# A change to a kernel

A Trainium2 kernel in raw Bass. Each change is traced through the code before it is run; then its result is given, and at the end why.

## The inputs

From the reference program:

~~~python
kernel_name = 'mk_seq_postln_d2_jaxref_r8_9fff14'
~~~

The reference program's inputs, by name, type and shape:

~~~text
L0_attn_q: float32 [2, 1024, 128]
L0_attn_Wq: float32 [128, 128]
L0_attn_Wk: float32 [128, 128]
L0_attn_Wv: float32 [128, 128]
L0_attn_Wo: float32 [128, 128]
L0_attn_gamma: float32 [16]
L0_ffn_gate_w: float32 [64, 128]
L0_ffn_gate_bias: float32 [64]
L0_ffn_Wg: float32 [64, 88, 128]
L0_ffn_Wu: float32 [64, 88, 128]
L0_ffn_Wd: float32 [64, 128, 88]
L0_ffn_Sg: float32 [176, 128]
L0_ffn_Su: float32 [176, 128]
L0_ffn_Sd: float32 [128, 176]
L1_attn_W_q: float32 [128, 128]
L1_attn_W_k: float32 [128, 128]
L1_attn_W_v: float32 [128, 128]
L1_attn_W_o: float32 [128, 128]
L1_attn_W_down_kv: float32 [128, 32]
L1_attn_W_up_k: float32 [32, 128]
L1_attn_W_up_v: float32 [32, 128]
L1_ffn_Wfc_s: float32 [128, 512]
L1_ffn_bfc_s: float32 [512]
L1_ffn_Wproj_s: float32 [512, 128]
L1_ffn_bproj_s: float32 [128]
L1_ffn_Wr: float32 [128, 8]
L1_ffn_Wfc: float32 [8, 128, 512]
L1_ffn_bfc: float32 [8, 512]
L1_ffn_Wproj: float32 [8, 512, 128]
L1_ffn_bproj: float32 [8, 128]
~~~

## The kernel

This version passes the check below. Parts that the changes do not touch are left out, as marked.

~~~python
from contextlib import ExitStack
import numpy as np
import concourse.bass as bass
from concourse import mybir
F32 = mybir.dt.float32
F32R = mybir.dt.float32r
BF16 = mybir.dt.bfloat16
ALU = mybir.AluOpType
ACT = mybir.ActivationFunctionType
AX = mybir.AxisListType
B, S, E = 2, 1024, 128
TOK = B * S
P = 128
H, HD = 16, 8
HQ = 4
NQUAD = H // HQ
NIT = B * NQUAD
HP = P // HQ
KB = S // P
GW = 512
NG = TOK // GW
NPART = 3
PAIRS = NPART * NPART * HD
# ... lines 24 to 32 left out
DL = 32
# ... lines 34 to 36 left out
class Sems:
    def __init__(self, nc, ctx):
        self.nc, self.ctx = nc, ctx
    def __call__(self, name):
        return self.ctx.enter_context(self.nc.semaphore(name))
# ... lines 42 to 44 left out
def sbuf(nc, ctx):
    return lambda name, shape, dt: ctx.enter_context(nc.sbuf_tensor(name, shape, dt))
def psum(nc, ctx):
    return lambda name, width=GW: ctx.enter_context(nc.psum_tensor(name, [P, width], F32))
def project_l0(nc, X, wq, wk, headsel, QS, KS, QN, KN):
    ROWS = 32
    with ExitStack() as ctx:
        sb, pb, sem = sbuf(nc, ctx), psum(nc, ctx), Sems(nc, ctx)
# ... lines 53 to 56 left out
        rest = sb("p0_rest", [P, 2, TOK], F32)
        part = sb("p0_part", [P, 2, NPART, TOK], BF16)
# ... lines 59 to 61 left out
        (loaded, proj_ready, squared, k2_done, norm_ready, part1, rest_done, part2, part3, norm_step, norm3, stored) = (
            sem(f"p0_{n}") for n in ("loaded", "proj_ready", "squared", "k2_done", "norm_ready", "part1", "rest_done",
                                     "part2", "part3", "norm_step", "norm3", "stored"))
# ... lines 65 to 141 left out
def pieces(a, b, cut=GW):
# ... lines 143 to 146 left out
def attention_l0(nc, x_dram, wv, gamma, QS, KS, QN, KN, OC, kept, load_ahead):
    NT = len(TILES0)
    RING, LAG = 3, 2
# ... lines 150 to 152 left out
    with ExitStack() as ctx:
        sb, pb, sem = sbuf(nc, ctx), psum(nc, ctx), Sems(nc, ctx)
        QP = [sb(f"a0_QP{s}", [P, HQ, S], BF16) for s in range(2)]
        KP = [sb(f"a0_KP{s}", [P, HQ, S], BF16) for s in range(2)]
        XB = [sb(f"a0_XB{s}", [P, S], F32) for s in range(2)]
        WV = [sb(f"a0_WV{s}", [P, P], F32) for s in range(2)]
        V = [sb(f"a0_V{s}", [P, S], F32) for s in range(2)]
        PR = [sb(f"a0_PR{T}", [P, HQ, S], F32) for T in range(NT)]
        OALL = sb("a0_OALL", [P, NIT, S], F32)
        gam, ng, lo, hi = (sb(f"a0_{n}", [P, H], F32) for n in ("gam", "ng", "lo", "hi"))
        ring = [pb(f"a0_ring{r}", S) for r in range(RING)]
        OUT = pb("a0_OUT", S)
# ... lines 165 to 167 left out
        ring_filled, ring_read, clamped, masked, pv_done, out_read = (
# ... lines 169 to 176 left out
        with nc.Block() as block:
# ... lines 178 to 210 left out
            def _(pool):
                set_slot(pool, nc.gpsimd, 1)
                def mask(it, T, s):
                    for j in range(HQ):
                        pool.wait_ge(clamped, it * (NT * HQ) + (T * HQ + j + 1))
                        pool.nop(nofuse=True)
                        for kb, c0, n in TILES0[T]:
                            d = PR[T][:, j, c0 + n - P:c0 + n]
                            last = nc.gpsimd.affine_select(out=d, in_=d, compare_op=ALU.is_gt, fill=0.0, base=0,
# ... lines 220 to 226 left out
            def _(pe):
                def values(it, k, s):
                    pe.wait_ge(pack_loaded[s], k * LOADS + LOADS)
                    if not isinstance(it, int) or it > 0:
                        pe.wait_ge(ring_read, it * STEPS - RING + 1)
                    for kb in range(KB):
                        last = nc.tensor.matmul(ring[0][:, kb * P:(kb + 1) * P], XB[s][:, kb * P:(kb + 1) * P],
                                                WV[s][:], start=True, stop=True)
                    last.then_inc(ring_filled, 1)
                def scores(it, T, j, s):
# ... lines 237 to 239 left out
                    for kb, c0, w in TILES0[T]:
                        for a, b in pieces(c0, c0 + w):
                            last = nc.tensor.matmul(ring[n % RING][:, a:b], KP[s][:, j, kb * P:(kb + 1) * P],
                                                    QP[s][:, j, a - c0:b - c0], start=True, stop=True)
                    last.then_inc(ring_filled, 1)
                def weigh(it, T, s, quarter):
# ... lines 246 to 250 left out
                    for kb, c0, w in TILES0[T]:
                        for a, b in pieces(0, w, GW // 2):
                            at, done = done, done + b - a
                            if at // (GW // 2) != quarter:
                                continue
                            for j in range(HQ):
                                rows = slice(j * HP, (j + 1) * HP)
                                last = nc.tensor.matmul(OUT[rows, a:b], V[s][:, kb * P + j * HP:kb * P + (j + 1) * HP],
# ... lines 259 to 342 left out
def add_and_norm(nc, name, X, Y, consts, signals, turn, W=None, OC=None, ready=None, out=None, load_ahead=None):
    mean_of = consts["mean_of"]
    TG = GW // P
    with ExitStack() as ctx:
        sb, pb, sem = sbuf(nc, ctx), psum(nc, ctx), Sems(nc, ctx)
        base = turn * NG
        C = [sb(f"{name}_C{g}", [P, GW], F32) for g in range(NG)]
        Q = [sb(f"{name}_Q{g}", [P, GW], F32) for g in range(NG)]
# ... lines 351 to 359 left out
        if out is not None:
            stored = sem(f"{name}_stored")
        def grp(t, g):
            return t[:, g * GW:(g + 1) * GW]
        with nc.Block() as block:
# ... lines 365 to 374 left out
            def _(pe):
                def spread_inverse(g):
                    pe.wait_ge(inv, base + g + 1)
                    for t in range(TG):
                        last = nc.tensor.matmul(scale[g][:, t * P:(t + 1) * P], inv_of[:, g, t:t + 1].to_broadcast([P, P]),
# ... lines 380 to 390 left out
                for g in range(NG):
                    pe.wait_ge(squared, base + g + 1)
                    for t in range(TG):
                        last = nc.tensor.matmul(scale[g][:, t:t + 1], Q[g][:, t * P:(t + 1) * P], mean_of[:, 0:1],
# ... lines 395 to 434 left out
NT_TOK = TOK // P
def route_l0(nc, X, gate_w, gate_bias, earlier, consts, routing):
    with ExitStack() as ctx:
        sb, pb, sem = sbuf(nc, ctx), psum(nc, ctx), Sems(nc, ctx)
        W = sb("r0_W", [P, NE0], F32)
# ... lines 440 to 450 left out
        psL = pb("r0_psL", NT_TOK * NE0)
        psT = [pb(f"r0_psT{g}") for g in range(NG)]
        loaded, logits, scored, step, turned, copied, kept, stored = (
            sem(f"r0_{n}") for n in ("loaded", "logits", "scored", "step", "turned", "copied", "kept", "stored"))
        with nc.Block() as block:
# ... lines 456 to 465 left out
            def _(pe):
                pe.wait_ge(loaded, 48)
                for t in range(NT_TOK):
                    last = nc.tensor.matmul(psL[:, t * NE0:(t + 1) * NE0], X[:, t * P:(t + 1) * P], W[:],
# ... lines 470 to 472 left out
                for t in range(NT_TOK):
                    last = nc.tensor.transpose(psT[t // 4][0:NE0, (t % 4) * P:(t % 4 + 1) * P], rw[:, t], consts["ident"][:])
# ... lines 475 to 527 left out
def experts_l0(nc, X, Y, routing, w_chunks):
    NW = 3
    NH = 4
# ... lines 531 to 543 left out
    with ExitStack() as ctx:
        sb, pb, sem = sbuf(nc, ctx), psum(nc, ctx), Sems(nc, ctx)
        XH, XL = sb("e0_XH", [P, TOK], F32R), sb("e0_XL", [P, TOK], F32R)
        RAW = [sb(f"e0_RAW{s}", [P, 3, P], F32) for s in range(NW)]
# ... lines 548 to 551 left out
        T = [sb(f"e0_T{s}", [P, GW], F32) for s in range(2)]
# ... lines 553 to 558 left out
        x_split = sem("x_split")
        w_loaded = [sem(f"w_loaded{s}") for s in range(NW)]
        w_split = [sem(f"w_split{s}") for s in range(NW)]
        route_loaded = [sem(f"route_loaded{s}") for s in range(NW)]
        gate_ready, up_ready, silu_done, mul_done, h_ready, high_done, low_dve, low_pool, down_done, y_done = (
            sem(n) for n in ("gate_ready", "up_ready", "silu_done", "mul_done", "h_ready",
# ... lines 565 to 567 left out
        with nc.Block() as block:
# ... lines 569 to 587 left out
            def _(pool):
                def split(c):
# ... lines 590 to 595 left out
                    nc.gpsimd.tensor_tensor(WL[s][:], RAW[s][:], WH[s][:].bitcast(F32), ALU.subtract).then_inc(w_split[s], 1)
# ... lines 597 to 608 left out
            def _(pe):
# ... lines 610 to 613 left out
                def down(n):
# ... lines 615 to 619 left out
                    for i, (w, h) in enumerate(((WH, HH), (WL, HH), (WH, HL))):
                        last = nc.tensor.matmul(acc[g][:], w[s][:, 2, :], h[n % NH][:], start=(n < NG and i == 0), stop=True,
                                                skip_group_check=True)
                    last.then_inc(down_done, 1)
# ... lines 624 to 639 left out
            def _(act):
# ... lines 641 to 645 left out
                def high(n):
# ... lines 647 to 649 left out
                    nc.scalar.activation(HH[n % NH][:], HT[n % NH][:], ACT.Copy).then_inc(high_done, 1)
# ... lines 651 to 656 left out
            def _(dve):
                nc.vector.tensor_copy(XH[:], X[:]).then_inc(x_split, 1)
                dve.wait_ge(x_split, 1)
                nc.vector.tensor_tensor(XL[:], X[:], XH[:].bitcast(F32), ALU.subtract).then_inc(x_split, 1)
# ... lines 661 to 672 left out
                for n in range(N):
# ... lines 674 to 676 left out
                    if n < NSH:
# ... lines 678 to 683 left out
                        continue
                    nc.vector.tensor_tensor(T[n % 2][:], SG[n % 2][:], psU[n % 2][:], ALU.mult).then_inc(mul_done, 1)
                    low(n - 1)
                    dve.wait_ge(mul_done, n + 1)
                    h_free(n)
                    if g == 0:
                        dve.wait_ge(route_loaded[c % NW], route_count(c))
                    nc.vector.tensor_tensor(HT[n % NH][:], T[n % 2][:], ROUTE[c % NW][:, grp(g)], ALU.mult).then_inc(h_ready, 1)
                low(N - 1)
                dve.wait_ge(down_done, N)
# ... lines 694 to 722 stand in the diff
                def store(g, w, i, done):
                    sp.dma_start((QS if w < 2 else KS)[:, w % 2, i, :, grp(g)], part(g, w, i)).then_inc(done, 16)
                for g in range(2):
                    for w in range(NV):
                        for i, written in enumerate((part1, part2)):
# ... lines 728 to 739 stand in the diff
                def first(g):
                    xg = X[:, grp(g)]
                    if g >= 2:
                        pe.wait_ge(kv_read, g - 1)
                    nc.tensor.matmul(psKV[g % 2][:], W["wk"][:], xg, start=True, stop=False)
                    nc.tensor.matmul(psKV[g % 2][:], W["wv"][:], xg, start=False, stop=True).then_inc(kv_ready, 1)
# ... lines 746 to 760 stand in the diff
                    pe.wait_ge(kv_read, g + 1)
# ... lines 762 to 777 stand in the diff
                    act.wait_ge(kv_ready, g + 1)
                    nc.scalar.activation(kv[:, grp(g)], psKV[g % 2][:], ACT.Copy).then_inc(kv_read, 1)
                def copy_lat(g):
                    act.wait_ge(lat_ready, g + 1)
                    nc.scalar.activation(lat[0:DL, grp(g)], psL[0:DL, :], ACT.Copy).then_inc(lat_read, 1)
                def first_part(g, w):
                    act.wait_ge(val_done, g * NV + w + 1)
                    nc.scalar.activation(part(g, w, 0), val[:, w, g % 2], ACT.Copy).then_inc(part1, 1)
                def second_part(g, w):
                    act.wait_ge(rest_done, g * NV + w + 1)
                    nc.scalar.activation(part(g, w, 1), rest[:, w, g % 2], ACT.Copy).then_inc(part2, 1)
                copy_kv(0)
                for g in range(NG):
                    if g == 0:
                        first_part(g, 0)
                        copy_lat(g)
                    else:
# ... lines 795 to 820 stand in the diff
                    for w in range(NV + 1):
                        if w < NV:
                            if w % 2 == 0:
                                dve.wait_ge(k_ready if w else q_ready, g + 1)
                            src = (psQ if w < 2 else psK)[g % 2]
                            nc.vector.tensor_tensor(val[:, w, g % 2], src[:], DEC[:, w, pos], ALU.mult).then_inc(val_done, 1)
                        if w:
                            dve.wait_ge(part1, g * NV + w)
                            if g >= 2:
# ... lines 830 to 850 stand in the diff
GROUPS = (0, 2, 1, 3)
TILES_BY = (2, 4, 6, 8, 10, 12, 13, 15, 16)
DIRECT = NHALF - 3
SC = GW // HD
MAX_ORDER = (0, 2, 1, 3)
def ahead_l1_attention(nc, ctx, a):
    sb, sem = sbuf(nc, ctx), Sems(nc, ctx)
# ... lines 858 to 864 stand in the diff
    for n, w in t["W"].items():
        sp.dma_start(w[:], a[n]).then_inc(t["loaded"], 16)
    sp.dma_start(t["WV"][:], a["upv"]).then_inc(t["loaded"], 16)
    sp.dma_start(t["DEC"][:], a["decays"].partition_broadcast(P)).then_inc(t["dec_loaded"], 16)
    sp.dma_start(t["COR"][:], a["correct"]).then_inc(t["cor_loaded"], 16)
    sp.dma_start(t["ID"][:], a["ident16"]).then_inc(t["cor_loaded"], 16)
class MaxPacks:
    Q_LOADS, K_LOADS = 8 * 16, 12 * 16
    def __init__(self, nc, ctx, QS, KS):
        sb, sem = sbuf(nc, ctx), Sems(nc, ctx)
        self.QS, self.KS = QS, KS
        self.Q = [sb(f"a1_QM{s}", [P, 2, 2, S], BF16) for s in range(2)]
        self.K = [sb(f"a1_KM{s}", [P, 2, 2, GW], BF16) for s in range(2)]
        self.q_loaded = [sem(f"qm_loaded{s}") for s in range(2)]
        self.k_loaded = [sem(f"km_loaded{s}") for s in range(2)]
    def load_q(self, eng, it):
        b, q, s = it // NQUAD, it % NQUAD, it % 2
        for g in GROUPS:
            heads = slice(q * HQ + g // 2 * 2, q * HQ + g // 2 * 2 + 2)
            for r in range(2):
                rows = slice(g * MROWS + r, (g + 1) * MROWS, 2)
                eng.dma_start(self.Q[s][rows].rearrange("r h a t -> r (h a) t"), self.QS[heads, :, 0:2, :, b * S:(b + 1) * S].rearrange("h a i d t -> (i d) (h a) t"))\
                    .then_inc(self.q_loaded[s], 16)
    def load_k(self, eng, it):
        b, q, s = it // NQUAD, it % NQUAD, it % 2
        for g in GROUPS:
            heads = slice(q * HQ + g // 2 * 2, q * HQ + g // 2 * 2 + 2)
            tok = slice(b * S + g % 2 * GW, b * S + (g % 2 + 1) * GW)
            r0 = g * MROWS
            eng.dma_start(self.K[s][r0:r0 + MROWS:2].rearrange("r h a t -> r (h a) t"), self.KS[heads, :, 0:2, :, tok].rearrange("h a i d t -> (i d) (h a) t"))\
                .then_inc(self.k_loaded[s], 16)
# ... lines 896 to 905 stand in the diff
    LEAD = NTILE + 6
    NGROUP = NHALF * NT
# ... lines 908 to 913 stand in the diff
        return 2 + next(g for g in range(NGROUP) if issued(g) >= NTILE * (h + 1))
    def tiles_until_turn(h):
        return issued(turn_group(h) - 1) if h else NTILE + 2
    turn_slots = [tiles_until_turn(h) + h for h in range(NHALF)]
    def tile_slot(m):
        return m + sum(tiles_until_turn(h) <= m for h in range(NHALF))
    def out_place(h):
        b, q, half = h // 2 // NQUAD, h // 2 % NQUAD, h % 2
        return slice(q * HQ * HD, (q + 1) * HQ * HD), slice(b * S + half * GW, b * S + (half + 1) * GW)
    def tiles_until(h):
        return issued(h * NT + NT - 2)
    def segments(T, half):
        a, b, cut = half * GW, (half + 1) * GW, T * P
        if cut > a:
            yield a, min(cut, b), T - 1, 0
        if cut < b:
            yield max(cut, a), b, T, 1
    def masks(T, half):
        return [(b, keep) for b, keep in ((T - 1, ALU.is_ge), (T, ALU.is_gt)) if 0 <= b < KB and b // 4 == half]
    def masked_groups(g):
        return sum(len(masks(k % NT, k // NT % 2)) > 0 for k in range(g + 1))
    with ExitStack() as ctx:
# ... lines 936 to 943 stand in the diff
        SUM, INV = ([sb(f"a1_{n}{s}", [HQ * HD, SC], F32) for s in range(2)] for n in ("SUM", "INV"))
        top = [sb(f"a1_top{s}", [P, NTILE], F32) for s in range(2)]
        neg_part = sb("a1_neg_part", [P, 2, 2 * NTILE], BF16)
        MT = sb("a1_MT", [2 * NTILE, 2, P], BF16)
        ring = [pb(f"a1_ring{r}") for r in range(NRING)]
        mring = [pb(f"a1_mring{r}", S) for r in range(2)]
        OUT = pb("a1_OUT")
        pack_loaded = [sem(f"pack_loaded{s}") for s in range(2)]
# ... lines 952 to 960 stand in the diff
            for half in range(2):
                tok = slice(b * S + half * GW, b * S + (half + 1) * GW)
                for r in range(NPART):
                    eng.dma_start(QP[s][r:PAIRS:NPART, half].rearrange("r h a t -> r (h a) t"),
                                  QS[heads, :, :, :, tok].rearrange("h a i d t -> (i d) (h a) t"))\
                        .then_inc(pack_loaded[s], 16)
        def load_pack_k(eng, it):
            b, q, s = it // NQUAD, it % NQUAD, it % 2
            tok, heads = slice(b * S, (b + 1) * S), slice(q * HQ, (q + 1) * HQ)
            for r in range(NPART):
                wrap = r + (NPART - r) * HD * NPART
                for i0, i1, rows in ((r, NPART, slice(r, wrap, NPART)), (0, r, slice(wrap, PAIRS, NPART))):
                    if i0 < i1:
                        eng.dma_start(KP[s][rows].rearrange("r h a t -> r (h a) t"),
                                      KS[heads, :, i0:i1, :, tok].rearrange("h a i d t -> (i d) (h a) t"))\
                            .then_inc(pack_loaded[s], 16)
        with nc.Block() as block:
            @block.sync
            def _(sp):
                def max_rows(h):
                    s = h // 2 % 2
                    sp.wait_ge(m_read, turn_slots[h] + 1)
                    for i in range(2):
                        sp.dma_start(QP[s][PAIRS + i:PAIRS + i + 1, h % 2].rearrange("p j a t -> p (j a t)"), MT[:, i, :]).then_inc(m_rows, 16)
                def store(h):
                    sp.wait_ge(out_read, h + 1)
                    sp.dma_start(OD[h], OST[h % 2][:]).then_inc(out_stored[h % 2], 16)
                def heads_of(h):
                    return OD[h].rearrange("(j r) t -> j r t", j=HQ)
                def fetch(h):
                    rows, tok = out_place(h)
                    sp.wait_ge(out_stored[h % 2], (h // 2 + 1) * 16)
                    sp.dma_start(OC[rows, tok], heads_of(h)[:, 0:HD, :]).then_inc(out_fetched[h % 2], 16)
                    if h < DIRECT:
                        sp.dma_start(SUM[h % 2][:], heads_of(h)[:, HD, :].rearrange("j (k c) -> j k c", c=SC)).then_inc(out_fetched[h % 2], 16)
                    else:
                        sp.dma_start(SPREAD[rows, h % 2], heads_of(h)[:, HD:HD + 1, :].to_broadcast([HQ, HD, GW])).then_inc(out_fetched[h % 2], 16)
                def store_inverse(h):
                    sp.wait_ge(inverse_done, h + 1)
                    sp.dma_start(RD[h].rearrange("j (k c) -> (j k) c", c=SC), INV[h % 2][:]).then_inc(inverse_stored[h % 2], 16)
                def spread_inverse(h):
                    rows, tok = out_place(h)
                    sp.wait_ge(inverse_stored[h % 2], (h // 2 + 1) * 16)
                    sp.dma_start(SPREAD[rows, h % 2], RD[h].unsqueeze(1).to_broadcast([HQ, HD, GW])).then_inc(inverse_spread[h % 2], 16)
                def store_late(n):
                    w, i, half = n % 4, n // 4 % NPART, n // (4 * NPART)
# ... lines 1007 to 1012 stand in the diff
                max_rows(0)
                mp.load_k(sp, 1)
                max_rows(1)
                for h in range(NHALF):
                    it = h // 2
                    if h:
                        store(h - 1)
                    if 2 <= h < DIRECT + 2:
# ... lines 1021 to 1024 left out
                        spread_inverse(h - 4)
                    if h > DIRECT:
                        fetch(h - 1)
                    if it + 1 < NIT:
                        if h % 2 == 0:
                            if it >= 1:
                                sp.wait_ge(s_read, it * 2 * UNITS)
                            load_pack_q(sp, it + 1)
                        if h % 2 == (it >= 1):
# ... lines 1034 to 1039 stand in the diff
                    if h % 2 == 0 and it + 2 < NIT:
                        sp.wait_ge(m_read, tile_slot((h + 2) * NTILE - 1) + 1)
                        if it + 2 == NQUAD:
                            sp.wait_ge(stored[1], LATE_STORES * 16)
                        mp.load_q(sp, it + 2)
                        mp.load_k(sp, it + 2)
                spread_inverse(DIRECT - 1)
                store(NHALF - 1)
                sp.wait_ge(scaled, NHALF - 2)
# ... lines 1049 to 1061 stand in the diff
                        if masks(T, half):
                            last.then_inc(masked, 1)
            @block.tensor
            def _(pe):
                def slot_free(k):
                    if k >= 2:
                        pe.wait_ge(m_read, k - 1)
                def max_tile(m):
                    h, i, k = m // NTILE, m % NTILE, tile_slot(m)
                    it, s = h // 2, h // 2 % 2
                    row, j = h % 2 * 4 + i // HQ, MAX_ORDER[i % HQ]
                    if h % 2 == 0 and i == 0:
                        pe.wait_ge(mp.q_loaded[s], (it // 2 + 1) * mp.Q_LOADS)
                        pe.wait_ge(mp.k_loaded[s], (it // 2 + 1) * mp.K_LOADS)
                    slot_free(k)
                    cut = (row + 1) * P
                    for var in (1, 0):
                        for half in range(2):
                            a, b = (half * GW, min(cut, (half + 1) * GW)) if var else (max(cut, half * GW), (half + 1) * GW)
                            if a < b:
                                rows = slice((2 * (j // 2) + half) * MROWS, (2 * (j // 2) + half + 1) * MROWS)
                                last = nc.tensor.matmul(mring[k % 2][:, a:b], mp.Q[s][rows, j % 2, var, row * P:(row + 1) * P],
                                                        mp.K[s][rows, j % 2, var, a - half * GW:b - half * GW], start=True, stop=True)
                    last.then_inc(m_filled, 1)
                def turn(h):
                    k = turn_slots[h]
                    pe.wait_ge(neg_done, 3 * (h + 1))
                    slot_free(k)
                    for part in range(2):
                        last = nc.tensor.transpose(mring[k % 2][0:2 * NTILE, part * GW:part * GW + P // 2].bitcast(BF16),
                                                   neg_part[:, part, :], ID[:])
                    last.then_inc(m_filled, 1)
# ... lines 1094 to 1099 left out
                def scores(g, j):
                    h, T, n = g // NT, g % NT, g * HQ + j
                    it, s = h // 2, h // 2 % 2
                    if T == 0 and j == 0:
                        if h % 2 == 0:
                            pe.wait_ge(pack_loaded[s], (it // 2 + 1) * PACK_LOADS)
                        pe.wait_ge(m_rows, (h + 1) * 32)
                    if n >= NRING:
                        pe.wait_ge(s_read, n - NRING + 1)
                    for a, b, kb, var in segments(T, h % 2):
                        last = nc.tensor.matmul(ring[n % NRING][:, a - h % 2 * GW:b - h % 2 * GW],
                                                KP[s][:, j, var, kb * P:(kb + 1) * P],
                                                QP[s][:, h % 2, j, var, a - h % 2 * GW:b - h % 2 * GW],
                                                start=True, stop=True)
                    last.then_inc(s_filled, 1)
                def weigh(g):
                    h, T = g // NT, g % NT
                    b0, q = h // 2 // NQUAD * KB, h // 2 % NQUAD
                    if masks(T, h % 2):
                        pe.wait_ge(masked, masked_groups(g) * HQ)
                    else:
                        pe.wait_ge(s_read, (g + 1) * HQ)
                    if T == 0 and h:
                        pe.wait_ge(out_read, h)
                    for a, b, kb, var in segments(T, h % 2):
                        a, b = a - h % 2 * GW, b - h % 2 * GW
# ... lines 1126 to 1140 stand in the diff
                            scores(g, j)
                        maxima(g)
                        scores(g, HQ - 1)
                    if g >= LAG:
                        weigh(g - LAG)
            @block.scalar
            def _(act):
                def copy_out(h):
                    act.wait_ge(pv_done, (h + 1) * NT)
# ... lines 1150 to 1164 stand in the diff
            @block.vector
            def _(dve):
                def take_max(m):
                    h, i, k = m // NTILE, m % NTILE, tile_slot(m)
                    row, at = h % 2 * 4 + i // HQ, MAX_ORDER[i % HQ] * 4 + i // HQ
                    dve.wait_ge(m_filled, k + 1)
                    c = S - P - row * P
                    nc.vector.tensor_tensor_reduce(out=junk[:, i % 2, :], in0=mring[k % 2][:], in1=COR[:, c:c + S], scale=1.0,
                                                   scalar=-3.0e38, op0=ALU.mult, op1=ALU.max,
                                                   accum_out=top[h % 2][:, at:at + 1]).then_inc(m_read, 1)
                def negate(h):
                    dve.wait_ge(m_read, tile_slot((h + 1) * NTILE - 1) + 1)
                    tops = top[h % 2][:].rearrange("p (j r) -> p j r", j=HQ)
                    high, low = (neg_part[:, i, :].rearrange("p (j a r) -> p j a r", j=HQ, a=2) for i in range(2))
                    nc.vector.tensor_scalar(high, tops.unsqueeze(2).to_broadcast([P, HQ, 2, NTILE // HQ]), -1.0, None, ALU.mult).then_inc(neg_done, 1)
                    dve.wait_ge(neg_done, 3 * h + 1)
                    for a in range(2):
                        nc.vector.scalar_tensor_tensor(low[:, :, a], tops, -1.0, high[:, :, a], ALU.mult, ALU.subtract).then_inc(neg_done, 1)
                def keep_rows(h):
                    k = turn_slots[h]
                    if h:
                        dve.wait_ge(m_rows, h * 32)
                    dve.wait_ge(m_filled, k + 1)
                    turned = mring[k % 2][0:2 * NTILE, :].bitcast(BF16).rearrange("p (a n) -> p a n", a=2)[:, :, 0:P]
                    nc.vector.tensor_copy(MT[:], turned).then_inc(m_read, 1)
                def invert(h):
                    dve.wait_ge(out_fetched[h % 2], (h // 2 + 1) * 32)
                    nc.vector.reciprocal(INV[h % 2][:], SUM[h % 2][:]).then_inc(inverse_done, 1)
                def scale(h):
# ... lines 1194 to 1196 left out
                    else:
                        dve.wait_ge(out_fetched[h % 2], (h // 2 + 1) * 32)
                        nc.vector.reciprocal(SPREAD[rows, h % 2], SPREAD[rows, h % 2]).then_inc(inverse_done, 1)
                        dve.wait_ge(inverse_done, h + 1)
                    nc.vector.tensor_tensor(OC[rows, tok], OC[rows, tok], SPREAD[rows, h % 2], ALU.mult).then_inc(scaled, 1)
                nc.vector.memset(OUT[:], 0.0).then_inc(out_clear, 1)
# ... lines 1203 to 1223 left out
                dve.wait_ge(scaled, NHALF)
G1 = 32
NX1 = NE1 + 1
def ahead_l1(nc, ctx):
    sb, sem = sbuf(nc, ctx), Sems(nc, ctx)
    return dict(
        W=sb("r1_W", [P, NE1], F32), tri=sb("r1_tri", [P, NE1, NE1], F32),
        RAW=[sb(f"e1_RAW{s}", [P, 2, HID], F32) for s in range(2)],
        BF=sb("e1_BF", [P, NX1 * CH1], F32), BP=sb("e1_BP", [P, NX1], F32),
        route_loaded=sem("r1_loaded"), bias_loaded=sem("bias_loaded"), w_loaded=[sem(f"w_loaded{s}") for s in range(2)])
def load_ahead_l1(sp, t, a):
    sp.dma_start(t["W"][:], a["wr"]).then_inc(t["route_loaded"], 16)
# ... lines 1236 to 1240 left out
def experts_l1(nc, X, Y, t, consts, gates_dram, w_experts):
# ... lines 1242 to 1244 left out
    NF, NH, ND = 3, 4, 4
    TURN_AT = 28
    LATE = 31
    with ExitStack() as ctx:
        sb, pb, sem = sbuf(nc, ctx), psum(nc, ctx), Sems(nc, ctx)
        W, tri, RAW, BF, BP = (t[n] for n in ("W", "tri", "RAW", "BF", "BP"))
# ... lines 1251 to 1267 left out
        logits, shifted, exped, step, copied, turned, gates_kept, gates_stored = (
            sem(f"r1_{n}") for n in ("logits", "shifted", "exped", "step", "copied", "turned", "gates_kept", "gates_stored"))
        xh_done, xl_done, w_split = sem("xh_done"), sem("xl_done"), [sem(f"w_split{s}") for s in range(2)]
        gate_loaded = [sem(f"gate_loaded{s}") for s in range(2)]
        hid_ready, gelu_done, high_act, high_dve, low_done, down_done, weighed, y_added = (
            sem(n) for n in ("hid_ready", "gelu_done", "high_act", "high_dve", "low_done", "down_done", "weighed", "y_added"))
# ... lines 1274 to 1279 left out
        with nc.Block() as block:
# ... lines 1281 to 1314 left out
            def _(pe):
# ... lines 1316 to 1338 left out
                def turn():
                    pe.wait_ge(copied, 1)
                    for m in range(NT_TOK):
                        g = m // 4
                        last = nc.tensor.matmul(psR[g * G1:(g + 1) * G1, (m % 4) * P:(m % 4 + 1) * P], gates[:, m], consts["ident"][:],
# ... lines 1344 to 1346 left out
                for m in range(NT_TOK):
                    last = nc.tensor.matmul(psR[:, m * NE1:(m + 1) * NE1], X[:, m * P:(m + 1) * P], W[:], start=True, stop=True)
# ... lines 1349 to 1358 left out
            def _(act):
# ... lines 1360 to 1371 left out
                for g in range(NG):
                    nc.scalar.activation(XH[:, grp(g)], X[:, grp(g)], ACT.Copy).then_inc(xh_done, 1)
                act.wait_ge(shifted, 1)
                nc.scalar.activation(pr[:], lg[:], ACT.Exp).then_inc(exped, 1)
# ... lines 1376 to 1382 left out
            def _(dve):
# ... lines 1384 to 1388 left out
                def low(n):
# ... lines 1390 to 1397 left out
                    nc.vector.tensor_tensor(HL[n % NH][:], GL[n % 4][:], HH[n % NH][:].bitcast(F32), ALU.subtract).then_inc(low_done, 1)
# ... lines 1399 to 1417 left out
                for g in range(NG):
                    dve.wait_ge(xh_done, g + 1)
                    v.tensor_tensor(XL[:, grp(g)], X[:, grp(g)], XH[:, grp(g)].bitcast(F32), ALU.subtract).then_inc(xl_done, 1)
# ... lines 1421 to 1425 left out
                v.tensor_tensor(lg[:], psl, wide(sm[:]), ALU.subtract).then_inc(shifted, 1)
# ... lines 1427 to 1470 left out
def build(nc, a, out):
# ... lines 1472 to 1476 left out
    q1 = nc.dram_tensor("q1_parts", (H, 2, NPART, HD, row), BF16).ap()
    k1 = nc.dram_tensor("k1_parts", (H, 2, NPART, HD, row), BF16).ap()
    o1 = nc.dram_tensor("o1_sums", (NHALF, P, GW), F32).ap()
    r1 = nc.dram_tensor("o1_inverse", (NHALF, HQ, GW), F32).ap()
    gates1 = nc.dram_tensor("gates1", (NE1, TOK), F32).ap()
    routing0 = nc.dram_tensor("routing0", (NE0, TOK), F32).ap()
    with ExitStack() as ctx:
        sb = sbuf(nc, ctx)
        X = sb("X", [P, TOK], F32)
# ... lines 1486 to 1497 left out
        with ExitStack() as part:
            OC, WO = sbuf(nc, part)("OC0", [P, TOK], F32), sbuf(nc, part)("WO0", [P, P], F32)
            wo_loaded, kept = Sems(nc, part)("wo0_loaded"), [Sems(nc, part)(f"out0_kept{b}") for b in range(B)]
            attention_l0(nc, a["xT"], a["wv0"], a["gamma"], q0, k0, qn0, kn0, OC, kept,
                         lambda sp: sp.dma_start(WO[:], a["wo0"]).then_inc(wo_loaded, 16))
            Y = sbuf(nc, part)("Y_a0", [P, TOK], F32)
            add_and_norm(nc, "n0a", X, Y, consts, signals, 0, WO, OC, lambda g: ((wo_loaded, 16), (kept[g // 2], NQUAD * HQ * 16)))
        OC1, WO1, wo1_loaded = sb("OC1", [P, TOK], F32), sb("WO1", [P, P], F32), Sems(nc, ctx)("wo1_loaded")
        attention = ExitStack()
        consts1 = ahead_l1_attention(nc, attention, a)
        with ExitStack() as part:
            Y = sbuf(nc, part)("Y_m0", [P, TOK], F32)
            route_l0(nc, X, a["gate_w"], a["gate_bias"], a["earlier"], consts, routing0)
            experts_l0(nc, X, Y, routing0, a["w_chunks"])
            def load_ahead(sp):
                load_ahead_l1_attention(sp, consts1, a)
                sp.dma_start(WO1[:], a["wo1"]).then_inc(wo1_loaded, 16)
            add_and_norm(nc, "n0m", X, Y, consts, signals, 1, load_ahead=load_ahead)
# ... lines 1516 to 1523 stand in the diff
                add_and_norm(nc, "n1a", X, Y, consts, signals, 2, WO1, OC1, lambda g: ((wo1_loaded, 16),),
                             load_ahead=lambda sp: load_ahead_l1(sp, early, a))
            Y = sbuf(nc, moe)("Y_m1", [P, TOK], F32)
            experts_l1(nc, X, Y, early, consts, gates1, a["w_experts"])
            add_and_norm(nc, "n1m", X, Y, consts, signals, 3, out=out)
def kernel(**inputs):
    import concourse.bacc as bacc
    import ml_dtypes
# ... lines 1532 to 1537 left out
    def with_sums(m):
        o = np.zeros((DL + 1, H, VC), m.dtype)
        o[:DL, :, :HD] = m.reshape(DL, H, HD)
        o[DL, :, HD] = 1
# ... lines 1542 to 1585 left out
~~~

## The check

Each version is built for the chip and then run in the instruction-level simulator with its race detector on. The run must end, and the outputs must be finite and agree with the reference within bounds. A version can fail by a data race, a semaphore race, a deadlock, NaN or inf, wrong values, a read of memory that it has not written, or a refusal by the build. The simulator fills memory that was never written with NaN and refuses most reads of bytes that still belong to an earlier tile.

## Change 1, to the kernel above

~~~diff
--- before.py
+++ after.py
@@ -694,29 +694,25 @@
                 for g in range(NG):
                     nc.vector.tensor_tensor(Y[:, grp(g)], X[:, grp(g)], acc[g][:], ALU.add).then_inc(y_done, 1)
                 dve.wait_ge(y_done, NG)
-def project_l1(nc, X, t, mp, QS, KS):
+def project_l1(nc, X, t, mp, late, PR, QS, KS):
     NV = 4
-    TB = GW // P
-    FILL = 2
-    PAIR_FILLS = TB // FILL
     with ExitStack() as ctx:
         sb, pb, sem = sbuf(nc, ctx), psum(nc, ctx), Sems(nc, ctx)
-        W, WV, DEC, V, late = t["W"], t["WV"], t["DEC"], t["V"], t["late"]
+        W, DEC = t["W"], t["DEC"]
+        lat, rest = PR[0:DL + 1, 2].rearrange("p j c -> p (j c)"), PR[:, 0:2].rearrange("p s w c -> p w s c")
         loaded, dec_loaded, first_stored, stored = (t[n] for n in ("loaded", "dec_loaded", "first_stored", "stored"))
-        kv, lat = sb("p1_kv", [P, TOK], F32), sb("p1_lat", [DL + 1, TOK], F32)
-        val, rest = sb("p1_val", [P, NV, 2, GW], F32), sb("p1_rest", [P, NV, 2, GW], F32)
+        kv = sb("p1_kv", [P, TOK], F32)
+        val = sb("p1_val", [P, NV, 2, GW], F32)
         early = sb("p1_early", [P, NV, NPART, S], BF16)
         psQ, psKV, psK = ([pb(f"p1_{n}{s}") for s in range(2)] for n in ("psQ", "psKV", "psK"))
-        psL, psV = pb("p1_psL"), pb("p1_psV")
-        q_ready, kv_ready, kv_read, lat_ready, lat_read, k_ready, v_ready, v_kept, val_done, rest_done, part1, part2, part3, ones_set = (
-            sem(f"p1_{n}") for n in ("q_ready", "kv_ready", "kv_read", "lat_ready", "lat_read", "k_ready", "v_ready", "v_kept",
+        psL = pb("p1_psL")
+        q_ready, kv_ready, kv_read, lat_ready, lat_read, k_ready, val_done, rest_done, part1, part2, part3, ones_set = (
+            sem(f"p1_{n}") for n in ("q_ready", "kv_ready", "kv_read", "lat_ready", "lat_read", "k_ready",
                                      "val_done", "rest_done", "part1", "part2", "part3", "ones_set"))
         def grp(g):
             return slice(g * GW, (g + 1) * GW)
         def part(g, w, i):
             return (early, late)[g // 2][:, w, i, g % 2 * GW:(g % 2 + 1) * GW]
-        def third_on_dve(g, w):
-            return g == NG - 1 and w % 2 == 1
         with nc.Block() as block:
             @block.sync
             def _(sp):
@@ -728,12 +724,12 @@
                             sp.wait_ge(written, g * NV + w + 1)
                             store(g, w, i, first_stored)
                 sp.wait_ge(first_stored, 2 * NV * 2 * 16)
+                mp.load_k(sp, 0)
                 mp.load_q(sp, 0)
                 for g in range(2):
                     for w in range(NV):
                         sp.wait_ge(part3, g * NV + w + 1)
                         store(g, w, 2, stored[0])
-                sp.wait_ge(stored[0], 2 * NV * 16)
             @block.tensor
             def _(pe):
                 pe.wait_ge(loaded, 16 * (len(W) + 1))
@@ -746,15 +742,7 @@
                     if g >= 2:
                         pe.wait_ge(val_done, (g - 2) * NV + 2)
                     nc.tensor.matmul(psQ[g % 2][:], W["wq"][:], xg, start=True, stop=True).then_inc(q_ready, 1)
-                def values(f):
-                    if f:
-                        pe.wait_ge(v_kept, f)
-                    for n in range(FILL):
-                        at = (f * FILL + n) * P
-                        last = nc.tensor.matmul(psV[:, n * VW:(n + 1) * VW], lat[:, at:at + P], WV[:], start=True, stop=True)
-                    last.then_inc(v_ready, 1)
                 first(0)
-                pe.wait_ge(ones_set, 1)
                 for g in range(NG):
                     if g + 1 < NG:
                         first(g + 1)
@@ -762,16 +750,10 @@
                     if g >= 1:
                         pe.wait_ge(lat_read, g)
                     nc.tensor.matmul(psL[0:DL, :], W["down"][:], kv[:, grp(g)], start=True, stop=True).then_inc(lat_ready, 1)
-                    if g:
-                        values((g - 1) * PAIR_FILLS)
                     pe.wait_ge(lat_read, g + 1)
                     if g >= 2:
                         pe.wait_ge(val_done, (g - 1) * NV)
                     nc.tensor.matmul(psK[g % 2][:], W["upk"][:], lat[0:DL, grp(g)], start=True, stop=True).then_inc(k_ready, 1)
-                    if g:
-                        values((g - 1) * PAIR_FILLS + 1)
-                values((NG - 1) * PAIR_FILLS)
-                values((NG - 1) * PAIR_FILLS + 1)
             @block.scalar
             def _(act):
                 def copy_kv(g):
@@ -795,26 +777,16 @@
                         first_part(g, 0)
                     if g + 1 < NG:
                         copy_kv(g + 1)
-                    first_part(g, 1)
-                    second_part(g, 0)
-                    first_part(g, 2)
-                    if g + 1 < NG:
-                        copy_lat(g + 1)
-                    second_part(g, 1)
-                    first_part(g, 3)
-                    second_part(g, 2)
-                    second_part(g, 3)
-                    if g == NG - 2:
-                        act.wait_ge(first_stored, 2 * NV * 2 * 16)
-                        mp.load_k(act, 0)
+                    for w in range(1, NV):
+                        first_part(g, w)
+                        if g < 2:
+                            second_part(g, w - 1)
+                        if w == 2 and g + 1 < NG:
+                            copy_lat(g + 1)
+                    if g < 2:
+                        second_part(g, NV - 1)
             @block.vector
             def _(dve):
-                def keep_values(f):
-                    dve.wait_ge(v_ready, f + 1)
-                    nc.vector.tensor_copy(V[:, f * FILL:(f + 1) * FILL].rearrange("p n c -> p (n c)"), psV[:, 0:FILL * VW]).then_inc(v_kept, 1)
-                def third_part(g, w):
-                    dve.wait_ge(part2, g * NV + w + 1)
-                    nc.vector.tensor_tensor(part(g, w, 2), rest[:, w, g % 2], part(g, w, 1), ALU.subtract)
                 dve.wait_ge(dec_loaded, 16)
                 for g in range(NG):
                     pos = slice((g % 2) * GW, (g % 2 + 1) * GW)
@@ -830,21 +802,16 @@
                                 dve.wait_ge(part3, (g - 2) * NV + w)
                             nc.vector.tensor_tensor(rest[:, w - 1, g % 2], val[:, w - 1, g % 2], part(g, w - 1, 0),
                                                     ALU.subtract).then_inc(rest_done, 1)
-                            if g and w % 2 == 0:
-                                keep_values((g - 1) * PAIR_FILLS + w // 2 - 1)
-                for w in range(1, NV, 2):
-                    third_part(NG - 1, w)
-                    keep_values((NG - 1) * PAIR_FILLS + w // 2)
             @block.gpsimd
             def _(pool):
                 nc.gpsimd.memset(lat[DL:DL + 1, :], 1.0).then_inc(ones_set, 1)
-                for g in range(NG):
+                pool.wait_ge(ones_set, 1)
+                for g in range(2):
                     for w in range(NV):
-                        if third_on_dve(g, w):
-                            continue
                         pool.wait_ge(part2, g * NV + w + 1)
                         nc.gpsimd.tensor_tensor(part(g, w, 2), rest[:, w, g % 2], part(g, w, 1), ALU.subtract).then_inc(part3, 1)
 NHALF = 2 * NIT
+NPR = 3
 VC = HD + 1
 VW = H * VC
 MROWS = 32
@@ -858,7 +825,7 @@
     return dict(
         W={n: sb(f"p1_{n}", list(a[n].shape), F32) for n in ("wq", "wk", "wv", "down", "upk")},
         WV=sb("p1_WV", [DL + 1, VW], F32), DEC=sb("p1_DEC", [P, 4, S], F32), COR=sb("a1_COR", [P, 2 * S - P], F32),
-        ID=sb("a1_ID", [P, P], BF16), V=sb("a1_V", [P, B * KB, VW], F32), late=sb("p1_late", [P, 4, NPART, S], BF16),
+        ID=sb("a1_ID", [P, P], BF16),
         loaded=sem("p1_loaded"), dec_loaded=sem("p1_dec_loaded"), cor_loaded=sem("cor_loaded"),
         first_stored=sem("p1_first_stored"), stored=[sem(f"p1_stored{b}") for b in range(B)])
 def load_ahead_l1_attention(sp, t, a):
@@ -896,10 +863,9 @@
             for i in range(2):
                 eng.dma_start(self.K[s][r0 + 1 + i * 2 * HD:r0 + (i + 1) * 2 * HD:2].rearrange("r h a t -> r (h a) t"), self.KS[heads, :, 1 - i, :, tok].rearrange("h a d t -> d (h a) t"))\
                     .then_inc(self.k_loaded[s], 16)
-def attention_l1(nc, t, mp, ones16, QS, KS, OD, RD, OC):
+def attention_l1(nc, t, mp, late, PR, ones16, QS, KS, OD, RD, OC):
     NT = KB + 1
     LAG = 2
-    NPR = 3
     NRING = 3
     NTILE = HQ * KB // 2
     NMAX = NHALF * NTILE
@@ -908,6 +874,8 @@
     UNITS = NT * HQ
     PACK_LOADS = (6 + 5) * 16
     LATE_STORES = 4 * NPART * 2
+    FILL = GW // VW
+    NFILL = -(-B * KB // FILL)
     def issued(g):
         return min(NMAX, LEAD + NTILE * (g // NT) + TILES_BY[g % NT]) if g >= 0 else LEAD
     def turn_group(h):
@@ -936,8 +904,9 @@
         sb, pb, sem = sbuf(nc, ctx), psum(nc, ctx), Sems(nc, ctx)
         QP = [sb(f"a1_QP{s}", [PAIRS + 2, 2, HQ, 2, GW], BF16) for s in range(2)]
         KP = [sb(f"a1_KP{s}", [PAIRS + 2, HQ, 2, S], BF16) for s in range(2)]
-        PR = [sb(f"a1_PR{r}", [P, HQ, GW], F32) for r in range(NPR)]
-        COR, ID, V, late, stored = (t[n] for n in ("COR", "ID", "V", "late", "stored"))
+        COR, ID, WV, stored = (t[n] for n in ("COR", "ID", "WV", "stored"))
+        V = sb("a1_V", [P, B * KB, VW], F32)
+        lat, rest = PR[0:DL + 1, 2].rearrange("p j c -> p (j c)"), PR[:, 0:2].rearrange("p s w c -> p w s c")
         junk = sb("a1_junk", [P, 2, S], BF16)
         OST = [sb(f"a1_OST{s}", [P, GW], F32) for s in range(2)]
         SPREAD = sb("a1_SPREAD", [P, 2, GW], F32)
@@ -952,9 +921,9 @@
         cor_loaded = t["cor_loaded"]
         out_stored, out_fetched, inverse_stored, inverse_spread = ([sem(f"{n}{half}") for half in range(2)] for n in (
             "out_stored", "out_fetched", "inverse_stored", "inverse_spread"))
-        ones_loaded, out_clear, s_filled, s_read, m_filled, m_read, masked, pv_done, out_read, neg_done, m_rows, inverse_done, scaled = (
+        ones_loaded, out_clear, s_filled, s_read, m_filled, m_read, masked, pv_done, out_read, neg_done, m_rows, inverse_done, scaled, mid_done, low_done, v_ready, v_kept = (
             sem(n) for n in ("ones_loaded", "out_clear", "s_filled", "s_read", "m_filled", "m_read", "masked", "pv_done", "out_read",
-                             "neg_done", "m_rows", "inverse_done", "scaled"))
+                             "neg_done", "m_rows", "inverse_done", "scaled", "mid_done", "low_done", "v_ready", "v_kept"))
         def load_pack_q(eng, it):
             b, q, s = it // NQUAD, it % NQUAD, it % 2
             heads = slice(q * HQ, (q + 1) * HQ)
@@ -1007,6 +976,7 @@
                     tok = slice(S + half * GW, S + (half + 1) * GW)
                     sp.dma_start((QS if w < 2 else KS)[:, w % 2, i, :, tok], late[:, w, i, half * GW:(half + 1) * GW])\
                         .then_inc(stored[1], 16)
+                sp.wait_ge(stored[0], 2 * 4 * 16)
                 load_pack_k(sp, 0)
                 load_pack_q(sp, 0)
                 mp.load_q(sp, 1)
@@ -1034,6 +1004,8 @@
                             load_pack_k(sp, it + 1)
                     if 0 < h < NHALF - 1:
                         max_rows(h + 1)
+                    if h == 1:
+                        sp.wait_ge(low_done, 8)
                     if 1 <= h <= 3:
                         for n in range((h - 1) * LATE_STORES // 3, h * LATE_STORES // 3):
                             store_late(n)
@@ -1049,13 +1021,18 @@
                 fetch(NHALF - 1)
             @block.gpsimd
             def _(pool):
+                for half in range(2):
+                    at = slice(half * GW, (half + 1) * GW)
+                    for w in range(4):
+                        pool.wait_ge(mid_done, half * 4 + w + 1)
+                        nc.gpsimd.tensor_tensor(late[:, w, 2, at], rest[:, w, half], late[:, w, 1, at], ALU.subtract).then_inc(low_done, 1)
                 for g in range(NGROUP):
                     T, half = g % NT, g // NT % 2
                     for j in range(HQ):
                         for n, (b, keep) in enumerate(masks(T, half)):
                             if n == 0:
                                 pool.wait_ge(s_read, g * HQ + j + 1)
-                            d = PR[g % NPR][:, j, b * P - half * GW:(b + 1) * P - half * GW]
+                            d = PR[:, g % NPR, j, b * P - half * GW:(b + 1) * P - half * GW]
                             step = -1 if b < T else 1
                             last = nc.gpsimd.affine_select(out=d, in_=d, compare_op=keep, fill=0.0, base=0,
                                                            pattern=[[step, P]], channel_multiplier=-step)
@@ -1126,15 +1103,32 @@
                         for j in range(HQ):
                             v0 = (q * HQ + j) * VC
                             last = nc.tensor.matmul(OUT[j * HP:j * HP + VC, a:b], V[:, b0 + kb, v0:v0 + VC],
-                                                    PR[g % NPR][:, j, a:b], start=(T == 0), stop=(T == NT - 1), skip_group_check=True)
+                                                    PR[:, g % NPR, j, a:b], start=(T == 0), stop=(T == NT - 1), skip_group_check=True)
                     last.then_inc(pv_done, 1)
+                def values(f):
+                    if f >= NRING:
+                        pe.wait_ge(v_kept, f - NRING + 1)
+                    for n in range(f * FILL, min(f * FILL + FILL, B * KB)):
+                        last = nc.tensor.matmul(ring[f % NRING][:, n % FILL * VW:(n % FILL + 1) * VW], lat[:, n * P:(n + 1) * P], WV[:],
+                                                start=True, stop=True)
+                    last.then_inc(v_ready, 1)
+                def keep_busy(n):
+                    nc.tensor.matmul(ring[n % NRING][:], ID[:], ID[:].unsqueeze(1).to_broadcast([P, GW // P, P]), start=True, stop=True)
                 pe.wait_ge(cor_loaded, 32)
-                pe.wait_ge(out_clear, 1)
                 for m in range(LEAD):
                     if m == tiles_until_turn(0):
                         turn(0)
                     max_tile(m)
+                    if m < NFILL:
+                        values(m)
+                    else:
+                        pe.wait_ge(v_kept, NFILL)
+                        for n in range(3):
+                            keep_busy(n)
+                for n in range(8):
+                    keep_busy(n)
                 pe.wait_ge(ones_loaded, 32)
+                pe.wait_ge(out_clear, 1)
                 for g in range(NGROUP + LAG):
                     if g < NGROUP:
                         for j in range(HQ - 1):
@@ -1150,15 +1144,25 @@
                     if h >= 2:
                         act.wait_ge(out_stored[h % 2], h // 2 * 16)
                     nc.scalar.activation(OST[h % 2][:], OUT[:], ACT.Copy).then_inc(out_read, 1)
+                def keep_values(f):
+                    n = min(FILL, B * KB - f * FILL)
+                    act.wait_ge(v_ready, f + 1)
+                    nc.scalar.activation(V[:, f * FILL:f * FILL + n].rearrange("p n c -> p (n c)"), ring[f % NRING][:, 0:n * VW], ACT.Copy).then_inc(v_kept, 1)
                 for s in range(2):
                     act.dma_start(KP[s][PAIRS:PAIRS + 2].rearrange("p j a t -> p (j a t)"), ones16).then_inc(ones_loaded, 16)
+                for n in range(8):
+                    w, half = n % 4, n // 4
+                    nc.scalar.activation(late[:, w, 1, half * GW:(half + 1) * GW], rest[:, w, half], ACT.Copy).then_inc(mid_done, 1)
+                    if n < NFILL:
+                        keep_values(n)
+                act.wait_ge(low_done, 8)
                 for g in range(NGROUP):
                     for j in range(HQ):
                         n = g * HQ + j
                         act.wait_ge(s_filled, n + 1)
                         if j == 0 and g >= NPR:
                             act.wait_ge(pv_done, g - NPR + 1)
-                        nc.scalar.activation(PR[g % NPR][:, j, :], ring[n % NRING][:], ACT.Exp).then_inc(s_read, 1)
+                        nc.scalar.activation(PR[:, g % NPR, j, :], ring[n % NRING][:], ACT.Exp).then_inc(s_read, 1)
                     if g % NT == LAG - 1 and g >= NT:
                         copy_out(g // NT - 1)
                 copy_out(NHALF - 1)
@@ -1516,8 +1520,9 @@
         with ExitStack() as moe:
             with attention as part:
                 packs = MaxPacks(nc, part, q1, k1)
-                project_l1(nc, X, consts1, packs, q1, k1)
-                attention_l1(nc, consts1, packs, a["ones16"], q1, k1, o1, r1, OC1)
+                late, PR = sbuf(nc, part)("p1_late", [P, 4, NPART, S], BF16), sbuf(nc, part)("a1_PR", [P, NPR, HQ, GW], F32)
+                project_l1(nc, X, consts1, packs, late, PR, q1, k1)
+                attention_l1(nc, consts1, packs, late, PR, a["ones16"], q1, k1, o1, r1, OC1)
             early = ahead_l1(nc, moe)
             with ExitStack() as part:
                 Y = sbuf(nc, part)("Y_a1", [P, TOK], F32)
~~~

### Trace

1. Hunks in order.
   - `project_l1` takes `late` and `PR`. `lat` becomes `PR[0:33, 2]` and `rest` becomes `PR[:, 0:2]`. `psV`, `v_ready` and `v_kept` go.
   - SP: `mp.load_k(sp, 0)` joins `load_q`, and the closing `stored[0]` wait goes.
   - PE: `values` and the `ones_set` wait go.
   - ACT: second parts only for g < 2.
   - DVE: third parts and `keep_values` go.
   - Pool: third parts only for g < 2.
   - `V` and `late` leave the ahead dict.
   - `attention_l1`: V is allocated inside. SP waits for `stored[0]`, and later `low_done`. Pool makes late third parts, ACT makes late second parts and keeps V, and PE runs `values` and `keep_busy`. The `out_clear` wait moves later.
   - `build`: `late` and one `PR` tensor are allocated outside both calls.

2. Shapes. `PR` is [128, 3, 4, 512] fp32, 24576 bytes per partition. `lat` is [33, 4*512 = 2048], equal to TOK. `rest[:, w, s]` is `PR[:, s, w]`, 512 wide. Slots 0 and 1 hold rest and slot 2 holds lat, so they are disjoint. Every view keeps partitions in dim 0.

3. Is rest overwritten too early at g = 2 and 3? DVE waits `part3 >= (g-2)*NV + w`: 1 for the first, 8 for the last. Pool increments it 2*4 = 8 times, each after `part2`, which follows the ACT read. The counts meet. `part1` reaches 16 and `part2` reaches 8, and no remaining waiter asks for more. At g = 3 nothing overwrites rest.

4. The last rest writes (g = 3) are no longer consumed in the block. Does ACT see them in the next one? The passing version left `third_part(3, 3)` with no increment, and read V in attention with no wait on the last `v_kept`. The block boundary likely orders compute engines' work. This says nothing of the DMAs here, issued by SP and ACT, whose completion only a semaphore shows.

5. Values. FILL = 512//144 = 3 and NFILL = ceil(16/3) = 6. PE runs `values(0..5)` after `max_tile(0..5)`. f = 3 waits `v_kept >= 1` and f = 5 waits 3. ACT keeps fill n after late copy n, for n = 0..5, and the last fill has one block. The output is at most 432 fp32, inside one bank. Row 32 of `lat` is the memset of 1.0, and rows 0..31 come from `copy_lat`. At m = 6 PE waits `v_kept >= 6`, so `keep_busy` and later scores reuse ring banks after ACT has read them, and `weigh` reads a complete V.

6. Deadlock? ACT needs `v_ready`, and PE needs DVE's `m_read` and ACT's `v_kept`. `values(3)` needs only fill 0. Pool needs `mid_done` 1..8, which ACT gives in its loop; ACT then waits `low_done >= 8`. `turn(0)` falls at m = 18, after the fills. No cycle appears in the printed lines.

7. Does Exp destroy rest or lat? Exp g = 0 and 1 come after `low_done >= 8`, so Pool's reads are finished, and ACT's own reads precede through `mid_done`. Exp g = 2 overwrites lat after ACT has waited `v_ready` 6. At h = 1, SP waits `low_done >= 8` before `store_late`, which covers all parts.

8. `keep_busy`: bf16 ID against a [128, 4, 128] broadcast gives 512 columns, after `cor_loaded >= 32`. PSUM: 3 ring + 4 mring + 1 OUT = 8 banks; the project uses 7. `out_clear` is still waited before the first `weigh`. SBUF: V, late and PR were already resident in attention, so growth is small.

9. The removed `sp.wait_ge(stored[0], 2 * NV * 16)`. The last SP work in the project block is now `store(g, w, 2, stored[0])`, eight DMAs that read `early`. `early` belongs to the project's ExitStack and is freed on return. The wait reappears on SP in attention: `sp.wait_ge(stored[0], 2 * 4 * 16)`, 128, matching the increments. It covers SP's `load_pack_k(sp, 0)` and `load_pack_q`. Does anything else write the freed bytes first?

10. Offsets from the common stack level after PR.
    - Project: kv 0..8192, val 8192..24576, early 24576..49152.
    - Attention: QP0 0..16384, QP1 16384..32768, KP0 32768..49152, KP1 49152..65536, V above that.
    - KP0 lies wholly inside early. In early, w = 1, i = 2 lies at 24576 + 6144 + 4096 = 34816..36864, and w = 2 and 3 follow inside KP0 too.

11. ACT's first attention instructions are `act.dma_start(KP[s][PAIRS:PAIRS + 2]..., ones16)`, with no wait. They write partitions 72 and 73 over all 16384 bytes of KP0. The project's stores read all 128 partitions of early's third parts, partitions 72 and 73 included. Could `first_stored` order them? It counts only i = 0 and 1. `part3` shows the data was computed, not that the DMA has read it. Only SP waits on `stored[0]`, and SP gives ACT no signal before the ones DMAs. The Trainium skill's DMA page says nothing orders DMAs across queues and engines except the full completion semaphore, so the read and the write are unordered.

12. Other early writers: V, junk and OST lie above 49152. SP's QP and KP loads come after the wait. `mp.load_k` and `load_q` target persistent buffers and read parts 0 and 1 after `first_stored`. Only the ones DMA is exposed.

13. Weighing. Counts, values and PSUM reuse close. The unordered pair is SP's DMA read of `early` (w = 1..3, i = 2, partitions 72 and 73) against ACT's DMA write of `KP[0]` rows 72 and 73. In time the stores probably end during g = 2 and 3, so values may be right, but no semaphore orders them. The forecast is a data race. The remaining doubt is whether the block boundary or the detector treats issued DMAs as finished.

Verdict before the run: it fails with a data race (chance of passing: 36 in 100).

### Result

The version failed with a data race.

~~~text
RaceCondition: Single-core race (core 0)
WRITE(a1_KP0) without proper synchronization with prior op READ(p1_early) that updates p1_stored0 to 32, but this WRITE only waited on p1_stored0 >= 0. Both are SDMA packets (numbered per (queue, engine) ring, over the whole run, in the order their producers registered them): prior is packets on HWDGE queue of SP (qSPDynamicHW) engines 0,1,2,3,4,5,6,7,8,9,10,11,12,13,14,15 (#365 on engine 0); current is packets on HWDGE queue of Activation (qActDynamicHW) engines 0,1 (#0 on engine 0): different DMA queues, and nothing but a waited semaphore orders packets across queues. Remedy: wait the earlie [cut]
Prior Instruction I-8510 :  SP DMACopy wait:S[p1_part3]>=2 out=[dt.bfloat16@q1_parts_set+92160:[[110592, 16], [2304, 8], [1, 512]]] in=[dt.bfloat16@p1_early_set+5120:[[12288, 128], [1, 1], [1, 512]]] queue=qSPDynamicHW mode=Copy oob_is_err=True cce_op=AluOpType.bypass single_packet=False ant_dge_precooked=False  update:S[p1_stored0]+=16
Current Instruction I-13461 : ACT DMACopy out=[dt.bfloat16@a1_KP0_set+589824:[[8192, 2], [1, 8192]]] in=[dt.bfloat16@in_ones16_set:[[8192, 2], [1, 8192]]] queue=qActDynamicHW mode=Copy oob_is_err=True cce_op=AluOpType.bypass single_packet=False ant_dge_precooked=True  update:S[ones_loaded]+=16
~~~

## Trying a fix

Step 11 already found it. The prior I-8510 waits `p1_part3` >= 2 and reads early at element 5120 (w = 1, i = 2), raising `p1_stored0` to 32. The current I-13461 starts at 589824 = 72*8192. ACT itself must wait for all 128 counts.

~~~diff
--- before.py
+++ after.py
@@ -1149,4 +1149,5 @@
                     act.wait_ge(v_ready, f + 1)
                     nc.scalar.activation(V[:, f * FILL:f * FILL + n].rearrange("p n c -> p (n c)"), ring[f % NRING][:, 0:n * VW], ACT.Copy).then_inc(v_kept, 1)
+                act.wait_ge(stored[0], 2 * 4 * 16)
                 for s in range(2):
                     act.dma_start(KP[s][PAIRS:PAIRS + 2].rearrange("p j a t -> p (j a t)"), ones16).then_inc(ones_loaded, 16)
~~~

Eight stores give `stored[0]` exactly 8 * 16 = 128, so ACT's wait shows every read of `early` finished before rows 72 and 73 of KP0 are written. The stores were issued in the previous block and depend on nothing ACT does later, so no deadlock arises. SP keeps its own wait for the loads it issues. No memory is added. The remaining risk is a second fault in the reused `PR` or ring banks, or in left-out lines. Chance of passing: 86 in 100.

The patched version passed the check.

The run confirms the ordering of the ones DMAs in the simulator; the patched version was not run on a chip. The patch cures the fault. It also holds ACT's late copies and `keep_values` behind the stores, which the fault did not need. `KP[1]`, above `early`, did not need the wait. "ACT itself must wait" is too strong: SP could issue the ones after its own wait. The other hunks were not tested alone.

## Why change 1 failed

The deciding rule is in the Trainium skill's DMA page: only a waited completion semaphore orders DMAs on different queues. In the kernel before the change, `sp.wait_ge(stored[0], 2 * NV * 16)` closed the project block, before any attention instruction. The change moved it into SP's attention stream, where ACT does not see it. A chip is exposed too: ones could go into `q1_parts` or `k1_parts`. Whether the timing would hit was not run.

The trace in hindsight. Steps 9 to 11 decided it: the moved wait, the offsets and the unwaited ACT DMA. One sentence of step 3 is false as written: at g = 3 DVE does overwrite `rest`, since `rest[:, w - 1, g % 2]` replaces the values of g = 1. The waits on `part3` for 5 to 8 make that safe, and only after g = 3 does nothing in the project block overwrite `rest`. The forecast does not rest on that sentence.

The result settles the doubt of step 13: neither the block boundary nor `part3` counts as completion of the issued stores. Step 4's claim that the boundary orders compute engines was inferred from the kernel before the change, not read from a printed line; the patched version's pass agrees with it in the simulator only. Step 13's remark that the stores probably end during g = 2 and 3 is a guess, not run.

To carry over. When a DMA completion wait moves past the point where a buffer of that DMA is freed, lay the next scope's buffers over the freed bytes. Then check every engine and queue that writes them (or reads them, where the DMA wrote the buffer), since the wait covers only the engine that performs it and what that engine later signals.
